# A change to a kernel

A Trainium2 kernel in raw Bass. Each change is traced through the code before it is run; then its result is given, and at the end why.

## The inputs

From the reference program:

~~~python
kernel_name = 'mk_vit_tower_cls_d1_tok_img256_r4_f965d7'
~~~

The reference program's inputs, by name, type and shape:

~~~text
x: float32 [32, 64, 64, 3]
cls_tok: float32 [1, 1, 64]
L0_tok_fc0_w: float32 [3, 32]
L0_tok_fc0_b: float32 [32]
L0_tok_sw0: float32 [32, 32, 20, 20]
L0_tok_cw0: float32 [32, 32]
L0_tok_cb0: float32 [32]
L0_tok_sw1: float32 [32, 32, 20, 20]
L0_tok_cw1: float32 [32, 32]
L0_tok_cb1: float32 [32]
L0_tok_sw2: float32 [32, 32, 20, 20]
L0_tok_cw2: float32 [32, 32]
L0_tok_cb2: float32 [32]
L0_tok_sw3: float32 [32, 32, 20, 20]
L0_tok_cw3: float32 [32, 32]
L0_tok_cb3: float32 [32]
L0_tok_fc1_w: float32 [32, 64]
L0_tok_fc1_b: float32 [64]
L0_tok_fc2_w: float32 [64, 1]
L0_tok_fc2_b: float32 [1]
L0_attn_w_qkv: float32 [64, 192]
L0_attn_b_qkv: float32 [192]
L0_attn_w_proj: float32 [64, 64]
L0_attn_b_proj: float32 [64]
L0_ffn_gate_w: float32 [64, 64]
L0_ffn_lattice_weights: float32 [64, 64, 64]
L0_ffn_out_w: float32 [64, 64]
L0_ffn_out_b: float32 [64]
L0_ffn_ln_g: float32 [64]
L0_ffn_ln_b: float32 [64]
~~~

## The kernel

This version passes the check below. Parts that the changes do not touch are left out, as marked.

~~~python
from contextlib import ExitStack
import concourse.bass as bass
from concourse import mybir
NIMG, GRID, CH, MODES, LAYERS = 32, 64, 32, 20, 4
FC = 64
RI = 2
B4 = 4
NG = 4
GIMG = B4 * NG
PASSES = NIMG // GIMG
PIX = GRID * GRID
BANK = 512
# ... lines 13 to 19 left out
ROUNDS = GIMG // 2
SPW = KYG * KOUT
N_MIX = (MIXB + 3) // 4
SETS = 2
RING = 5
SLOT = [0, 1, 2, 3, 4]
LAST = MODES - B4
FB = 4
EXPAND_AT = 4
BIAS = CH
DH0 = CH + 1
EH0 = DH0 + KOUT
TABLE = EH0 + 4 * Q
TOK = GRID + 1
HEADS, HD = 8, 8
EXPERTS, TOPK = 64, 6
RADIUS = 32
EH = EXPERTS // 2
EPS = 1e-5
NT = NIMG * TOK
BC = 4
NC = NIMG // BC
CT = BC * TOK
NZ = 5
ZT = NT // NZ
VH = HD + 1
LW = EXPERTS + 2
SENTINEL = -3.0e38
LB = 8
LK = NIMG // LB
PAIRS = EXPERTS // 2
PROJECT_AT = [(k + 2) * PAIRS + 8 + 2 * i for k in range(LK - 1) for i in range(LB // BC)]
ADD_AT = [n + 2 for n in PROJECT_AT]
CENTRE_AT = [(k + 2) * PAIRS + 14 for k in range(LK - 1)]
FINISH_AT = [(k + 2) * PAIRS + 20 for k in range(LK - 1)]
ZR = 6
# ... lines 56 to 62 stand in the diff
    return 6 + (i - ROWS_AT - 22) // 2 if i in (ROWS_AT + 22, ROWS_AT + 24) else None
SELECTED = EXPERTS // 16
LAG = 3
TAIL_LOADS = 13
CONST_LOADS = 8
F32, BF16 = mybir.dt.float32, mybir.dt.bfloat16
ALU = mybir.AluOpType
ACT = mybir.ActivationFunctionType
AX = mybir.AxisListType
class Count:
    def __init__(self, sem, per_turn, unit=1, credit=0):
        self.sem, self.stride, self.unit, self.credit = sem, per_turn * unit, unit, credit
class Steps:
    def __init__(self, eng):
        self.eng, self.turn = eng, 0
    def wait(self, count, done):
        value = self.turn * count.stride + done * count.unit + count.credit
        if value > 0:
            self.eng.wait_ge(count.sem, value)
    def next(self):
        self.turn += 1
def vit_kernel(nc, coords_w, coords_c, expand0, fc0_t, tables, spec_w, fc1_w, fc1_b, fc2_w, fc2_b,
               w_qkv, b_qk, b_v, w_proj, b_proj, gate_w, w_expert, out_w, out_b, ln_g, ln_b, cls_rows,
               head_mask, outside, band4, dft_w, idft_w, ident_in,
               spec_scr, hid_scr, out):
    ctx = ExitStack()
    with ctx:
        def sb(name, shape, dt=F32):
            return ctx.enter_context(nc.sbuf_tensor(name, shape, dt))
        def sem(name):
            return ctx.enter_context(nc.semaphore(name))
        X = sb("X", [128, NG, B4, 4, 4, GRID])
        XC = sb("XC", [128, GIMG, 2, GRID])
# ... lines 96 to 125 left out
        GATE, WO, OB = sb("GATE", [GRID, EXPERTS]), sb("WO", [128, GRID]), sb("OB", [TOK, GRID])
        LNG, LNB = sb("LNG", [TOK, GRID]), sb("LNB", [TOK, GRID])
# ... lines 128 to 157 left out
        H = arena[0:TOK, 0:2048].rearrange("p (b d) -> p b d", b=NIMG)
        Y = arena[0:TOK, 2048:6144].rearrange("p (b t d) -> p b t d", b=NIMG, t=2)
# ... lines 160 to 177 left out
        LG = arena[0:TOK, 14272:14272 + NIMG * LW].rearrange("p (b e) -> p b e", b=NIMG)
        LR = MIXED[0:TOK, 640:640 + NIMG * LW].rearrange("p (b e) -> p b e", b=NIMG)
        SC = XC[0:TOK].rearrange("p b c w -> p (b c w)").rearrange("p (b e) -> p b e", b=NIMG)
        SC3 = [m.rearrange("p (b g t e) -> p b g t e", b=LB, g=2, t=3)
               for m in (arena[0:TOK, 10272:10272 + LB * 6 * EH], arena[0:TOK, 12352:12352 + LB * 6 * EH])]
        F = SC
        ZX = modes_mem[:, NT:NT + ZR * ZT].rearrange("p (r t) -> p r t", r=ZR)
        LT = modes_mem[:, 0:NT]
        PARTS3 = sw_mem[:, 0:NT].bitcast(BF16).rearrange("p (g t) -> p g t", g=2)
        REST = sw_mem[:, 6 * HT + 1024:6 * HT + 1024 + 2 * NT].rearrange("p (g t) -> p g t", g=2)
        WE = spec_mem[:, 0:EXPERTS // 2 * GRID].rearrange("p (e d) -> p e d", d=GRID)
        SEL = sw_mem[:, 6 * HT:6 * HT + 1024].bitcast(BF16).rearrange("p (e n) -> p e n", n=128)
        SQ = T1[0:TOK].rearrange("p s a b -> p (s a b)")[:, 0:NIMG * GRID].rearrange("p (b d) -> p b d", b=NIMG)
        M8 = spec_mem[0:TOK, 2560:2560 + NIMG * 8].rearrange("p (b e) -> p b e", b=NIMG)
        smx = sb("smx", [TOK, NIMG, HEADS])
        emx = sb("emx", [TOK, NIMG, HEADS])
        rden = sb("rden", [TOK, NIMG, HEADS])
        st = sb("st", [TOK, 4, NIMG])
        h_in, last_h_in, tail_w = sem("tokens_loaded"), sem("last_tokens_loaded"), sem("tail_weights_loaded")
        middle_h_in, wide_zeroed = sem("middle_tokens_loaded"), sem("qkv_rows_zeroed")
        hidden_tokens = hid_scr.rearrange("p g b (h w) -> h (p g b) w", w=GRID)
        keys_zeroed, probs_zeroed = sem("lower_keys_zeroed"), sem("lower_probabilities_zeroed")
        we_in, sel_ready, zeros_set = sem("expert_weights_loaded"), sem("selector_ready"), sem("part_zeros_set")
        nv_full, nv_ready, em_ready, nw_ready = sem("outside_full"), sem("outside_ready"), sem("exp_max_ready"), sem("outside_weighed")
        ones_set = sem("ones_set")
        high_ready, rest_ready, mid_ready, lo_ready = sem("high_ready"), sem("rest_ready"), sem("middle_ready"), sem("low_ready")
        dve_step = sem("dve_step")
        var_ready, dev_ready = sem("variance_ready"), sem("deviation_ready")
        centred, squared, y_ready = sem("centred"), sem("squared"), sem("layernorm_ready")
# ... lines 207 to 212 stand in the diff
        k_full, k_ready = sem("k_full"), sem("k_ready")
        v_full, v_ready = sem("v_full"), sem("v_ready")
        km_ready, s_full, s_ready = sem("masked_keys_ready"), sem("scores_full"), sem("scores_ready")
        max_ready, sub_ready, exp_ready = sem("max_ready"), sem("shifted_ready"), sem("exp_ready")
        pt_full, pt_ready = sem("pt_full"), sem("pt_ready")
        o_full, o_ready = sem("o_full"), sem("o_ready")
        ot_full, ot_ready = sem("ot_full"), sem("ot_ready")
        pj_full, pj_ready = sem("projected_full"), sem("projected_ready")
        lg_full, lg_ready = sem("logits_full"), sem("logits_ready")
        le_ready, lx_ready, sc_ready = sem("shifted_logits_ready"), sem("exp_logits_ready"), sem("expert_scores_ready")
        st_full = sem("st_full")
        gt_full, gt_ready = sem("gate_rows_full"), sem("gate_rows_ready")
        bc_full, zx_ready, zx_used = sem("broadcast_full"), sem("zx_ready"), sem("zx_used")
        lt_full, lt_ready = sem("lt_full"), sem("lt_ready")
        f_full, f_ready = sem("ffn_full"), sem("ffn_ready")
        out_ready, last_ready, out_stored = sem("out_ready"), sem("last_chunk_ready"), sem("out_stored")
        SPR = [PSALL[:, 2 * i:2 * i + 2, 0:4 * TOK] for i in range(2)]
        PTP = PSALL[:, 4:6, 0:4 * TOK]
        def straight(eng, d, x):
            at = 64 * x + RI * B4 * d
            eng.dma_start(MODE[0][at:at + RI * B4].rearrange("p y k o -> p y (k o)"),
                          MIXED[NG * x:128:2 * NG, d * MODES * CH:(d + 1) * MODES * CH]
                          ).then_inc(straight_in.sem, 16)
        def tail_sync(sp):
            sp.dma_start(H[1:TOK, NIMG - B4:], hidden_tokens[:, NIMG - B4:]).then_inc(last_h_in, 16)
            sp.dma_start(WE, w_expert).then_inc(we_in, 16)
            for k in range(LK):
                a = slice(k * LB, (k + 1) * LB)
                if k < LK - 1:
# ... lines 242 to 245 left out
            sp.wait_ge(out_stored, 16 * LK)
        def tail_tensor(pe):
# ... lines 248 to 277 left out
            for c in range(NC + 2):
                if c < NC:
# ... lines 280 to 282 left out
                    transposes(c, lambda b: Y[:, b, 0, :], GRID, PS[c % 2], yt_full)
                if 1 <= c <= NC:
# ... lines 285 to 287 left out
            def scores(b):
                if b == 0:
                    pe.wait_ge(q_ready, NC)
                    pe.wait_ge(k_ready, NC)
                    pe.wait_ge(v_ready, NC)
                    pe.wait_ge(yt_ready, NC)
                    pe.wait_ge(nv_ready, NC)
# ... lines 295 to 335 left out
            def gate_rows(c):
# ... lines 337 to 342 left out
                if c % 2 == 0:
                    pe.wait_ge(y_ready, LK + c * BC // LB + 1)
                if c:
                    pe.wait_ge(lg_ready, c)
                transposes(c, lambda b: Y[:, b].rearrange("p t d -> p (t d)"), 128, PS[7] if c < 2 else PS[0], gt_full)
            def gate_logits(c):
                pe.wait_ge(gt_ready, c + 1)
                for i in range(BC):
                    b = c * BC + i
                    m = pe.matmul((PS[7] if c < 2 else PS[1])[0:TOK, i * EXPERTS:(i + 1) * EXPERTS], YT[0:GRID, b * TOK:(b + 1) * TOK],
                                  GATE[:], start=True, stop=True)
                m.then_inc(lg_full, 1)
            def score_rows(c):
                if c == 0:
                    pe.wait_ge(o_ready, NC)
                    pe.wait_ge(pj_ready, NC)
                pe.wait_ge(sc_ready, 2 * (c * BC // LB + 1))
                if c:
                    pe.wait_ge(rest_ready, c)
                for i in range(BC):
                    b = c * BC + i
                    for g in range(2):
                        m = pe.transpose(PS[6 + g][0:3 * EH, i * TOK:(i + 1) * TOK],
                                         SC3[b // LB % 2][:, b % LB, g].rearrange("p t e -> p (t e)"), ident[0:TOK, 0:TOK])
                m.then_inc(st_full, 1)
            for i in range(TAIL_STEPS):
# ... lines 369 to 384 left out
                if i in (PARTS_AT, PARTS_AT + 2):
                    score_rows((i - PARTS_AT) // 2)
            pe.wait_ge(gt_ready, NC)
            pe.wait_ge(lg_ready, NC)
# ... lines 389 to 391 left out
            def broadcast(n):
                z, ep = n // PAIRS, n % PAIRS
                if ep == 0:
                    pe.wait_ge(lo_ready, -(-(z + 1) * ZT // CT))
                if n >= 4 and n % 2 == 0:
                    pe.wait_ge(zx_ready, n // 2 - 1)
                m = pe.matmul(PS[n % 4][:, 0:ZT], SEL[:, ep % (EH // 2), :], PARTS3[:, 2 * ep // EH, z * ZT:(z + 1) * ZT],
                              start=True, stop=True)
                if n % 2:
                    m.then_inc(bc_full, 1)
            def expert_products(n):
                z, ep = n // PAIRS, n % PAIRS
                pe.wait_ge(zx_ready, n // 2 + 1)
                if ep == 0 and z >= 2:
                    pe.wait_ge(lt_ready, z - 1)
                for i in range(2):
                    m = pe.matmul(PS[4 + z % 2][64 * i:64 * i + GRID, 0:ZT], WE[:, ep + i, :], ZX[:, (n + i) % ZR, :],
                                  start=(ep == 0), stop=(ep == PAIRS - 2), tile_position=(0, 64 * i), skip_group_check=True)
                m.then_inc(zx_used, 1)
            def output_projection(c):
                pe.wait_ge(lt_ready, -(-(c + 1) * CT // ZT))
                if c == 0:
                    pe.wait_ge(rest_ready, NC)
                if c >= 2:
                    pe.wait_ge(f_ready, c - 1)
                for i in range(BC):
                    b = c * BC + i
                    m = pe.matmul(PS[6 + c % 2][0:TOK, i * GRID:(i + 1) * GRID], LT[:, b * TOK:(b + 1) * TOK], WO[:],
                                  start=True, stop=True)
                m.then_inc(f_full, 1)
            for n in range(0, NZ * PAIRS + 4, 2):
                if n in PROJECT_AT:
                    output_projection(PROJECT_AT.index(n))
                if n < NZ * PAIRS:
                    broadcast(n)
                    broadcast(n + 1)
# ... lines 428 to 435 stand in the diff
            act.wait_ge(tail_w, 16 * TAIL_LOADS)
            def feature_rows(c, rows, done):
                act.wait_ge(yt_full, done + c + 1)
                nc.scalar.copy(YT[0:rows, c * CT:(c + 1) * CT], PS[c % 2][0:rows, 0:CT]).then_inc(yt_ready, 1)
            def deviation(n, k):
                a = slice(k * LB, (k + 1) * LB)
                act.wait_ge(var_ready, n * LK + k + 1)
                nc.scalar.activation(st[:, 2, a], st[:, 1, a], ACT.Sqrt).then_inc(dev_ready, 1)
            def mask_keys(c, heads):
                for h in heads:
                    nc.scalar.activation(KM[:, c % 2, h, :], KT[:, c * CT:(c + 1) * CT], ACT.Copy,
                                         scale=HM[:, h:h + 1]).then_inc(km_ready, 1)
            for k in range(LK - 1):
                deviation(0, k)
            feature_rows(0, GRID, 0)
            for c in range(NC):
                if c == 3:
                    deviation(0, LK - 1)
                    act.wait_ge(k_ready, 1)
                if c >= 4:
                    mask_keys(0, range(2 * (c - 4), 2 * (c - 3)))
                if c + 1 < NC:
                    feature_rows(c + 1, GRID, 0)
                act.wait_ge(q_full, c + 1)
                nc.scalar.activation(QT[:, c * CT:(c + 1) * CT], PS[2][0:GRID, 0:CT], ACT.Identity, bias=BQK[:, 0:1]
                                     ).then_inc(q_ready, 1)
                act.wait_ge(k_full, c + 1)
                nc.scalar.activation(KT[:, c * CT:(c + 1) * CT], PS[3][0:GRID, 0:CT], ACT.Identity, bias=BQK[:, 1:2]
# ... lines 464 to 466 left out
            outside_sums_out(act, NC - 1)
            act.wait_ge(k_ready, NC)
            def exp_logits(k):
                a = slice(k * LB, (k + 1) * LB)
                act.wait_ge(le_ready, k + 1)
                nc.scalar.activation(SC[:, a], SC[:, a], ACT.Exp).then_inc(lx_ready, 1)
# ... lines 473 to 475 left out
            def gate_logits_out(c):
                act.wait_ge(lg_full, c + 1)
                if c == 0:
                    act.wait_ge(km_ready, HEADS * NC)
                nc.scalar.copy(LG[:, c * BC:(c + 1) * BC, 0:EXPERTS],
                               (PS[7] if c < 2 else PS[1])[0:TOK, 0:BC * EXPERTS].rearrange("p (b e) -> p b e", b=BC)).then_inc(lg_ready, 1)
            def high_part(c):
                t = slice(c * CT, (c + 1) * CT)
                act.wait_ge(st_full, c + 1)
                nc.scalar.copy(PARTS3[0:3 * EH, :, t], PSALL[0:3 * EH, 6:8, 0:CT]).then_inc(high_ready, 1)
            def middle_part(c):
                t = slice(c * CT, (c + 1) * CT)
                act.wait_ge(rest_ready, c + 1)
                nc.scalar.copy(PARTS3[0:2 * EH, :, t], REST[0:2 * EH, :, t]).then_inc(mid_ready, 1)
            for i in range(TAIL_STEPS):
                if i < NIMG - BC:
                    c, r = i // BC, i % BC
                    if r == 0 and c:
                        act.wait_ge(s_full, c * BC)
                    mask_keys(c + 1, range(2 * r, 2 * r + 2))
                if 1 <= i <= NIMG:
                    b = i - 1
                    act.wait_ge(sub_ready, b + 1)
                    nc.scalar.activation(PR[:, b % 4], PR[:, b % 4], ACT.Exp).then_inc(exp_ready, 1)
                    if b % BC == BC - 1:
                        a = slice(b - BC + 1, b + 1)
                        nc.scalar.activation(emx[:, a], smx[:, a], ACT.Exp, scale=-1.0).then_inc(em_ready, 1)
                if i >= LAG and i - LAG < NIMG:
                    b = i - LAG
                    act.wait_ge(pt_full, b + 1)
                    if b >= 2:
                        act.wait_ge(o_full, b - 1)
                    nc.scalar.copy(PT[:, b % 2].rearrange("p (a h) t -> p a (h t)", a=2), PTP[0:TOK]).then_inc(pt_ready, 1)
                if LAG + 1 < i < NIMG + LAG + 2 and (i - LAG - 2) % BC == BC - 1:
                    turn_out(act, (i - LAG - 2) // BC)
                if LN_STEP + 7 <= i < LN_STEP + 7 + LK * LB and (i - LN_STEP - 7) % LB == 0:
                    deviation(1, (i - LN_STEP - 7) // LB)
                if rows_step(i - 1) is not None:
                    gate_logits_out(rows_step(i - 1))
                if rows_step(i) is not None:
                    gate_rows_out(rows_step(i))
                if i == CHOICE_AT + 2:
                    exp_logits(0)
                if i in (PARTS_AT, PARTS_AT + 2):
                    high_part((i - PARTS_AT) // 2)
                if i in (PARTS_AT + 3, PARTS_AT + 5):
# ... lines 522 to 534 stand in the diff
                nc.scalar.copy(LT[:, z * ZT:(z + 1) * ZT], PS[4 + z % 2][:, 0:ZT]).then_inc(lt_ready, 1)
            deviation(2, LK - 1)
        def outside_sums_out(act, c):
            act.wait_ge(nv_full, c + 1)
            nc.scalar.copy(NV[:, c * BC:(c + 1) * BC, :], PS[5 + c % 2][0:TOK, 0:BC * GRID].rearrange("p (b d) -> p b d", b=BC)
                           ).then_inc(nv_ready, 1)
# ... lines 541 to 546 stand in the diff
                a = slice(k * LB, (k + 1) * LB)
                pool.wait_ge(centred, n * LK + k + 1)
                nc.gpsimd.tensor_tensor(Y[:, a, 1, :] if n < 2 else SQ[:, a], TMP[:, a], TMP[:, a], ALU.mult).then_inc(squared, 1)
            pool.wait_ge(mix_full.sem, PASSES * LAYERS * mix_full.stride)
            nc.gpsimd.memset(KMZ[GRID:128], 0.0).then_inc(keys_zeroed, 1)
            pool.wait_ge(keys_zeroed, 1)
            nc.gpsimd.memset(PTZ[GRID:128], 0.0).then_inc(probs_zeroed, 1)
            pool.wait_ge(probs_zeroed, 1)
            for g in range(2):
                nc.gpsimd.memset(PARTS3[3 * EH:128, g], 0.0).then_inc(zeros_set, 1)
                pool.wait_ge(zeros_set, g + 1)
            for k in range(LK):
                square(0, k)
            def residual_and_bias(k):
                a = slice(k * LB, (k + 1) * LB)
                nc.gpsimd.tensor_tensor(H[:, a], H[:, a], BP[:].unsqueeze(1).broadcast_to([TOK, LB, GRID]), ALU.add).then_inc(hb_ready, 1)
            def weigh_outside(c):
                a = slice(c * BC, (c + 1) * BC)
                pool.wait_ge(em_ready, c + 1)
                nc.gpsimd.tensor_tensor(NV[:, a].rearrange("p b (h e) -> p (b h) e", h=HEADS),
                                        NV[:, a].rearrange("p b (h e) -> p (b h) e", h=HEADS),
                                        emx[:, a].rearrange("p b h -> p (b h)").unsqueeze(2).broadcast_to([TOK, BC * HEADS, HD]),
                                        ALU.mult).then_inc(nw_ready, 1)
            def chosen_scores(k):
# ... lines 571 to 578 stand in the diff
                pool.wait_ge(weighed, c // 2 + 1)
                t = slice(c * CT, (c + 1) * CT)
                pool.wait_ge(mid_ready, c + 1)
                nc.gpsimd.tensor_tensor(PARTS3[0:EH, :, t], REST[0:EH, :, t], PARTS3[0:EH, :, t], ALU.subtract).then_inc(lo_ready, 1)
            pool.wait_ge(nv_ready, NC)
            for i in range(TAIL_STEPS):
                if i < NIMG:
                    pool.wait_ge(max_ready, i + 1)
                    nc.gpsimd.tensor_tensor(PR[:, i % 4], PR[:, i % 4],
                                            smx[:, i, :].unsqueeze(2).broadcast_to([TOK, HEADS, TOK]),
                                            ALU.subtract).then_inc(sub_ready, 1)
                if i < 3 * SELECTED:
                    r, e = EH * (i // SELECTED), i % SELECTED * 8
                    pool.wait_ge(sub_ready, i + 1)
                    nc.gpsimd.tensor_copy(SEL[r:r + EH].rearrange("p a n -> p (a n)").rearrange("p (e n) -> p e n", e=EH)[:, e:e + 8],
                                          ident[r:r + EH, r + e:r + e + 8].unsqueeze(2).broadcast_to([EH, 8, GRID])
                                          ).then_inc(sel_ready, 1)
                    pool.wait_ge(sel_ready, i + 1)
                if i == 3 * SELECTED:
                    pool.wait_ge(sub_ready, i + 1)
                    nc.gpsimd.memset(SEL[3 * EH:128], 0.0).then_inc(sel_ready, 1)
                    pool.wait_ge(sel_ready, i + 1)
                if i < NIMG and i % LB == 5:
                    residual_and_bias(i // LB)
                if BC <= i <= NIMG and i % BC == min(1, NIMG - i):
                    weigh_outside(i // BC - 1)
                if LN_STEP < i < LN_STEP + LK * LB and (i - LN_STEP - 3) % LB == 0:
                    square(1, (i - LN_STEP - 3) // LB)
                if i == CHOICE_AT + 5:
# ... lines 608 to 622 stand in the diff
                    a = slice(k * LB, (k + 1) * LB)
                    pool.wait_ge(ln_ready, k + 1)
                    nc.gpsimd.tensor_tensor(TMP[:, a], TMP[:, a], LNG[:].unsqueeze(1).broadcast_to([TOK, LB, GRID]), ALU.mult
                                            ).then_inc(scaled, 1)
                    pool.wait_ge(scaled, k + 1)
                    nc.gpsimd.tensor_tensor(TMP[:, a], TMP[:, a], H[:, a], ALU.add).then_inc(out_ready, 1)
        def tail_vector(dve):
            steps = [0]
            def link(ins):
                steps[0] += 1
                ins.then_inc(dve_step, 1)
                dve.wait_ge(dve_step, steps[0])
            def over(x, n=LB):
                return x.unsqueeze(2).broadcast_to([TOK, n, GRID])
            def rows(x, n):
                return x.unsqueeze(1).broadcast_to([TOK, n, GRID])
            def centre(src, k):
                a = slice(k * LB, (k + 1) * LB)
                link(nc.vector.reduce_sum(st[:, 0, a], src[:, a], AX.X))
                link(nc.vector.tensor_scalar(st[:, 0, a], st[:, 0, a], 1.0 / GRID, None, ALU.mult))
                nc.vector.tensor_tensor(TMP[:, a], src[:, a], over(st[:, 0, a]), ALU.subtract).then_inc(centred, 1)
            def variances(squares, n, k):
                a = slice(k * LB, (k + 1) * LB)
                dve.wait_ge(squared, n * LK + k + 1)
                link(nc.vector.reduce_sum(st[:, 1, a], squares[:, a], AX.X))
                nc.vector.tensor_scalar(st[:, 1, a], st[:, 1, a], 1.0 / GRID, EPS, ALU.mult, ALU.add).then_inc(var_ready, 1)
            def deviations(n, k):
                a = slice(k * LB, (k + 1) * LB)
                dve.wait_ge(dev_ready, n * LK + k + 1)
                link(nc.vector.reciprocal(st[:, 3, a], st[:, 2, a]))
                return a
            def first_norm(k):
                a = deviations(0, k)
                nc.vector.tensor_tensor(Y[:, a, 0, :], TMP[:, a], over(st[:, 3, a]), ALU.mult).then_inc(y_ready, 1)
            def in_head(m):
                if m in (9, 10):
# ... lines 659 to 661 left out
                    centre(H, m - 9)
                if m in (11, 12):
                    variances(Y[:, :, 1, :], 0, m - 11)
                if m == 15:
                    dve.wait_ge(middle_h_in, 16)
                    centre(H, 2)
            def tail():
                dve.wait_ge(tail_w, 16 * TAIL_LOADS)
                variances(Y[:, :, 1, :], 0, 2)
                for k in range(LK - 1):
                    first_norm(k)
                nc.vector.memset(V[:, :, :, HD:VH], 1.0).then_inc(ones_set, 1)
                for c in range(NC):
                    heads = lambda x: x.rearrange("p b (h e) -> p b h e", h=HEADS)
                    if c == 2:
                        dve.wait_ge(last_h_in, 16)
                        centre(H, LK - 1)
                        variances(Y[:, :, 1, :], 0, LK - 1)
                    if c == 4:
                        first_norm(LK - 1)
                    dve.wait_ge(v_full, c + 1)
                    nc.vector.tensor_tensor(V[:, c * BC:(c + 1) * BC, :, 0:HD],
                                            heads(PS[4][0:TOK, 0:BC * GRID].rearrange("p (b d) -> p b d", b=BC)),
                                            heads(rows(BV[:], BC)), ALU.add).then_inc(v_ready, 1)
                def attended(c):
                    a = slice(c * BC, (c + 1) * BC)
                    heads = lambda x: x.rearrange("p b (h e) -> p (b h) e", h=HEADS)
                    sums = PS[6][0:TOK, 0:BC * HEADS * VH].rearrange("p (n e) -> p n e", e=VH)
                    inverse = rden[:, a, :].rearrange("p b h -> p (b h)")
                    dve.wait_ge(o_full, (c + 1) * BC)
                    nc.vector.reciprocal(inverse.unsqueeze(2), sums[:, :, HD:VH])
                    dve.wait_ge(nw_ready, c + 1)
                    link(nc.vector.tensor_tensor(heads(O[:, a, :]), sums[:, :, 0:HD], heads(NV[:, a, :]), ALU.subtract))
                    nc.vector.tensor_tensor(heads(O[:, a, :]), heads(O[:, a, :]),
                                            inverse.unsqueeze(2).broadcast_to([TOK, BC * HEADS, HD]), ALU.mult).then_inc(o_ready, 1)
                def residual(c):
                    a = slice(c * BC, (c + 1) * BC)
                    dve.wait_ge(pj_full, c + 1)
                    dve.wait_ge(hb_ready, c * BC // LB + 1)
                    nc.vector.tensor_tensor(H[:, a, :], PS[7][0:TOK, 0:BC * GRID].rearrange("p (b d) -> p b d", b=BC),
                                            H[:, a, :], ALU.add).then_inc(pj_ready, 1)
                def choice(k, step):
                    a = slice(k * LB, (k + 1) * LB)
                    if step == 0:
                        dve.wait_ge(lg_ready, (k + 1) * LB // BC)
# ... lines 707 to 716 stand in the diff
                            m = nc.vector.match_replace(LR[:, b, :], M8[:, b, :], LG[:, b, :], -SENTINEL)
                        link(m)
                    if step == 4:
                        nc.vector.tensor_tensor(TMP[:, a], LR[:, a, 0:EXPERTS], LG[:, a, 0:EXPERTS], ALU.not_equal).then_inc(chosen, 1)
                    if step == 6:
# ... lines 722 to 733 stand in the diff
                    nc.vector.tensor_tensor(REST[0:2 * EH, :, t], PSALL[0:2 * EH, 6:8, 0:CT], PARTS3[0:2 * EH, :, t], ALU.subtract
                                            ).then_inc(rest_ready, 1)
                for i in range(TAIL_STEPS):
                    if i < NIMG:
                        dve.wait_ge(s_full, i + 1)
                        if i >= 4:
                            dve.wait_ge(pt_full, i - 3)
                        nc.vector.tensor_tensor(
                            PR[:, i % 4].rearrange("p (a h) t -> p a (h t)", a=2), SPR[i % 2][0:TOK],
                            BAND4[:].unsqueeze(1).broadcast_to([TOK, 2, 4 * TOK]), ALU.mult).then_inc(s_ready, 1)
                        dve.wait_ge(s_ready, i + 1)
                        nc.vector.reduce_max(smx[:, i, :], PR[:, i % 4], AX.X).then_inc(max_ready, 1)
                    if LAG + 1 <= i <= NIMG + LAG and (i - LAG - 1) % BC == BC - 1:
                        attended((i - LAG - 1) // BC)
                    if LAG + 2 < i < NIMG + LAG + 3 and (i - LAG - 3) % BC == BC - 1:
                        residual((i - LAG - 3) // BC)
                    if i >= LN_STEP:
                        k, step = (i - LN_STEP) // LB, (i - LN_STEP) % LB
                        a, past = slice(k * LB, (k + 1) * LB), slice((k - 1) * LB, k * LB)
                        if k < LK and step == 0:
                            dve.wait_ge(pj_ready, (k + 1) * LB // BC)
                            nc.vector.reduce_sum(st[:, 0, a], H[:, a], AX.X).then_inc(sum_ready, 1)
                        if k < LK and step == 1:
                            dve.wait_ge(sum_ready, k + 1)
                            nc.vector.tensor_scalar(st[:, 0, a], st[:, 0, a], 1.0 / GRID, None, ALU.mult).then_inc(mean_ready, 1)
                        if k < LK and step == 2:
                            dve.wait_ge(mean_ready, k + 1)
                            nc.vector.tensor_tensor(TMP[:, a], H[:, a], over(st[:, 0, a]), ALU.subtract).then_inc(centred, 1)
                        if k < LK and step == 5:
                            dve.wait_ge(squared, LK + k + 1)
                            nc.vector.reduce_sum(st[:, 1, a], Y[:, a, 1, :], AX.X).then_inc(square_sum_ready, 1)
                        if k < LK and step == 6:
                            dve.wait_ge(square_sum_ready, k + 1)
                            nc.vector.tensor_scalar(st[:, 1, a], st[:, 1, a], 1.0 / GRID, EPS, ALU.mult, ALU.add).then_inc(var_ready, 1)
                        if 0 < k <= LK and step == 0:
                            dve.wait_ge(dev_ready, LK + k)
                            nc.vector.reciprocal(st[:, 3, past], st[:, 2, past]).then_inc(inverse_ready, 1)
                        if 0 < k <= LK and step in (1, 2):
                            at = slice((k - 1) * LB + (step - 1) * BC, (k - 1) * LB + step * BC)
                            dve.wait_ge(inverse_ready, k)
                            nc.vector.tensor_tensor(Y[:, at], TMP[:, at].unsqueeze(2).broadcast_to([TOK, BC, 2, GRID]),
                                                    st[:, 3, at].unsqueeze(2).unsqueeze(3).broadcast_to([TOK, BC, 2, GRID]), ALU.mult
                                                    ).then_inc(half_ready if step == 1 else y_ready, 1)
                    if i == CHOICE_AT - 1:
                        dve.wait_ge(ho_out.sem, PASSES * ho_out.stride)
                        link(nc.vector.memset(LG[:, :, EXPERTS:LW], SENTINEL))
                    if CHOICE_AT <= i <= CHOICE_AT + 8:
                        choice(0, i - CHOICE_AT)
                    if i in (PARTS_AT + 2, PARTS_AT + 4):
# ... lines 783 to 790 stand in the diff
                def centre_last(k):
                    dve.wait_ge(f_ready, (k + 1) * LB // BC)
                    centre(F, k)
                def finish_last(k):
                    variances(SQ, 2, k)
                    a = deviations(2, k)
                    nc.vector.tensor_tensor(TMP[:, a], TMP[:, a], over(st[:, 3, a]), ALU.mult).then_inc(ln_ready, 1)
                for n in range(0, NZ * PAIRS, 2):
                    z = n // PAIRS
                    dve.wait_ge(bc_full, n // 2 + 1)
                    if n >= ZR:
                        dve.wait_ge(zx_used, (n - ZR) // 2 + 1)
                    nc.vector.tensor_tensor(ZX[:, n % ZR:n % ZR + 2, :], PSALL[:, n % 4:n % 4 + 2, 0:ZT],
# ... lines 804 to 814 stand in the diff
                        centre_last(CENTRE_AT.index(n))
                    if n in FINISH_AT:
                        finish_last(FINISH_AT.index(n))
                for c in range(len(ADD_AT), NC):
                    add_projection(c)
                centre_last(LK - 1)
                finish_last(LK - 1)
                a = slice(NIMG - LB, NIMG)
                dve.wait_ge(ln_ready, LK)
                link(nc.vector.tensor_tensor(TMP[:, a], TMP[:, a], rows(LNG[:], LB), ALU.mult))
                nc.vector.tensor_tensor(TMP[:, a], TMP[:, a], H[:, a], ALU.add).then_inc(last_ready, 1)
            return in_head, tail
        block = ctx.enter_context(nc.Block())
        @block.sync
        def _(sp):
            def load_coords(p):
                sp.dma_start(COORDS.rearrange("p s h u c v -> p (s h u c v)"), coords_w[p]).then_inc(xw_in.sem, 16)
                sp.dma_start(XC[:].rearrange("p b c w -> p (b c w)"), coords_c[p]).then_inc(xc_in.sem, 16)
            load_coords(0)
            for dst, src in [(DW, dft_w), (TABLES, tables)]:
                sp.dma_start(dst[:], src).then_inc(first_consts, 16)
            for dst, src in [(E0, expand0), (F0, fc0_t), (EW, idft_w), (ident, ident_in),
                             (W1, fc1_w), (B1, fc1_b), (W2, fc2_w), (B2, fc2_b)]:
                sp.dma_start(dst[:], src).then_inc(consts, 16)
            sp.wait_ge(ring_zeroed, 1)
            turn, passes = Steps(sp), Steps(sp)
            def load_piece(kxd, layer):
                slot = SLOT[kxd]
                if slot in SLOT[:kxd]:
                    turn.wait(piece_used, SLOT.index(slot) + 1)
                else:
                    turn.wait(piece_used, -SLOT[::-1].index(slot))
# ... lines 847 to 875 left out
            for p in range(PASSES):
# ... lines 877 to 884 left out
                for n in range(NG):
                    if p == PASSES - 1 and n == 1:
                        sp.wait_ge(ho_out.sem, ho_out.stride)
                        sp.dma_start(H[0:1], cls_rows).then_inc(h_in, 16)
                        sp.dma_start(H[1:TOK, 0:GIMG], hidden_tokens[:, 0:GIMG]).then_inc(h_in, 16)
                    if p == PASSES - 1 and n == NG - 1:
                        sp.wait_ge(ho_out.sem, ho_out.stride + 128 * n)
                        sp.dma_start(H[1:TOK, GIMG:NIMG - B4], hidden_tokens[:, GIMG:NIMG - B4]).then_inc(middle_h_in, 16)
# ... lines 893 to 902 left out
        def _(pe):
            pe.sem_inc(piece_used.sem, piece_used.credit)
            pe.sem_inc(x_full.sem, x_full.credit)
# ... lines 906 to 1013 left out
            def pointwise(l, n, t):
                for half in range(2):
# ... lines 1016 to 1019 left out
                    for z in range(2):
                        p, bank = 2 * z + half, PS[2 * half + z]
                        row = slice(Q * p, Q * p + Q)
                        for q in range(4):
                            col = slice(Q * q, Q * q + Q)
# ... lines 1025 to 1131 left out
        def _(act):
            act.sem_inc(x_ready.sem, x_ready.credit)
# ... lines 1134 to 1194 left out
        def _(dve):
# ... lines 1196 to 1198 left out
            dve.sem_inc(g_ready.sem, g_ready.credit)
# ... lines 1200 to 1251 left out
            for p in range(PASSES):
# ... lines 1253 to 1260 left out
                for m in range(GIMG):
# ... lines 1262 to 1268 left out
                    nc.vector.tensor_scalar(HO[:, m % 4, :], PS[m % 2], B2[:, 0:1], None, ALU.add
# ... lines 1270 to 1275 left out
        def _(pool):
# ... lines 1277 to 1280 left out
            for dst, src in [(WQKVZ[0:GRID], w_qkv), (BQK, b_qk), (BV, b_v), (WP, w_proj), (BP, b_proj), (GATE, gate_w),
                             (WO, out_w), (OB, out_b), (LNG, ln_g), (LNB, ln_b), (HM, head_mask),
# ... lines 1283 to 1287 left out
def constants():
# ... lines 1289 to 1316 left out
    band = (np.abs(np.subtract.outer(np.arange(TOK), np.arange(TOK))) <= RADIUS).astype(f)
# ... lines 1318 to 1323 left out
def layout(inputs):
# ... lines 1325 to 1366 left out
    d["w_expert"] = ffn["lattice_weights"].reshape(EXPERTS // 2, 128, GRID).transpose(1, 0, 2)
# ... lines 1368 to 1387 left out
~~~

## The check

Each version is built for the chip and then run in the instruction-level simulator with its race detector on. The run must end, and the outputs must be finite and agree with the reference within bounds. A version can fail by a data race, a semaphore race, a deadlock, NaN or inf, wrong values, a read of memory that it has not written, or a refusal by the build. The simulator fills memory that was never written with NaN and refuses most reads of bytes that still belong to an earlier tile. The race detector takes semaphore waits and drains, with what follows from them, as order. Queue order serves between TensorE's matmuls and transposes, except in the row-tile case below; on another engine it does not order a compute instruction's write after an earlier compute instruction's read, whatever the distance. It also counts as data races, when nothing orders them, two engines on one PSUM bank and 32-partition quadrant, reads included; two matmuls from different row tiles of one tiling mode into one bank and quadrant; and two Pool instructions in which different Q7 cores both read or both write the same 16 partitions, the cores being counted from each operand's start partition. A wait on an engine's compute instruction covers its earlier compute instructions. Most reads of SBUF or PSUM bytes last written under another tensor's name are refused, padding included.

## Change 1, to the kernel above

~~~diff
--- before.py
+++ after.py
@@ -56,7 +56,7 @@
 LN_STEP = 13
 ROWS_AT, CHOICE_AT, PARTS_AT = 26, 32, 40
 TAIL_STEPS = 52
-CHOICE_PAIR = [None, 0, 10, 20]
+CHOICE_PAIRS = [None] + [[first + s * span // 12 for s in range(13)] for first, span in ((0, 12), (13, 14), (28, 12))]
 def rows_step(i):
     if i <= ROWS_AT + 5 * BC:
         return (i - ROWS_AT) // BC if i >= ROWS_AT and (i - ROWS_AT) % BC == 0 else None
@@ -207,6 +207,7 @@
         hb_ready, hl_ready, ob_ready = sem("residual_and_bias_ready"), sem("residual_and_shift_ready"), sem("output_bias_ready")
         sum_ready, mean_ready, square_sum_ready = sem("sums_ready"), sem("means_ready"), sem("square_sums_ready")
         inverse_ready, half_ready = sem("inverse_deviations_ready"), sem("first_half_normalized")
+        top_ready, weight_ready = sem("top_scores_ready"), sem("score_weights_ready")
         chosen, weighed, ln_ready, scaled = sem("chosen"), sem("chosen_weighed"), sem("last_layernorm_ready"), sem("last_scaled")
         yt_full, yt_ready = sem("yt_full"), sem("yt_ready")
         q_full, q_ready = sem("q_full"), sem("q_ready")
@@ -428,8 +429,9 @@
                 if n >= 4:
                     expert_products(n - 4)
                 for k in range(1, LK):
-                    if n // 2 - CHOICE_PAIR[k] in (9, 11):
-                        score_rows(2 * k + (n // 2 - CHOICE_PAIR[k]) // 11)
+                    for s in (9, 11):
+                        if n // 2 == CHOICE_PAIRS[k][s]:
+                            score_rows(2 * k + s // 11)
             for c in range(len(PROJECT_AT), NC):
                 output_projection(c)
         def tail_scalar(act):
@@ -522,13 +524,13 @@
                     middle_part((i - PARTS_AT) // 4)
             exp_logits(1)
             for z in range(NZ):
-                for k in ([1], [2, 3])[z] if z < 2 else []:
+                for k in [z + 1] if z + 1 < LK else []:
                     high_part(2 * k)
                     middle_part(2 * k)
                     high_part(2 * k + 1)
+                    middle_part(2 * k + 1)
                     if k + 1 < LK:
                         exp_logits(k + 1)
-                    middle_part(2 * k + 1)
                 if z >= 2:
                     deviation(2, z - 2)
                 act.wait_ge(zx_used, (z + 1) * PAIRS // 2)
@@ -541,6 +543,14 @@
         def turn_out(act, c):
             act.wait_ge(ot_full, c + 1)
             nc.scalar.copy(OT[:, c % 2, :], PS[7][0:GRID, 0:CT]).then_inc(ot_ready, 1)
+        def shifted_logits(eng, k):
+            a = slice(k * LB, (k + 1) * LB)
+            eng.tensor_tensor(SC[:, a], LG[:, a, 0:EXPERTS], M8[:, a, 0:1].broadcast_to([TOK, LB, EXPERTS]), ALU.subtract
+                              ).then_inc(le_ready, 1)
+        def thrice_scores(eng, k, g):
+            a, thrice = slice(k * LB, (k + 1) * LB), [TOK, LB, 3, EH]
+            eng.tensor_tensor(SC3[k % 2][:, :, g], SC[:, a, g * EH:(g + 1) * EH].unsqueeze(2).broadcast_to(thrice),
+                              st[:, 3, a].unsqueeze(2).unsqueeze(3).broadcast_to(thrice), ALU.mult).then_inc(sc_ready, 1)
         def tail_pool(pool):
             pool.wait_ge(tail_w, 16 * TAIL_LOADS)
             def square(n, k):
@@ -571,8 +581,6 @@
                 a = slice(k * LB, (k + 1) * LB)
                 pool.wait_ge(chosen, k + 1)
                 pool.wait_ge(lx_ready, k + 1)
-                if k:
-                    pool.wait_ge(lo_ready, 2 * k)
                 nc.gpsimd.tensor_tensor(SC[:, a], SC[:, a], TMP[:, a], ALU.mult
                                         ).then_inc(weighed, 1)
             def low_part(c):
@@ -608,15 +616,32 @@
                     chosen_scores(0)
                 if i in (PARTS_AT + 4, PARTS_AT + 6):
                     low_part((i - PARTS_AT) // 6)
+            def output_bias(k):
+                a = slice(k * LB, (k + 1) * LB)
+                pool.wait_ge(lo_ready, 2 * k + 2)
+                nc.gpsimd.tensor_tensor(F[:, a], Y[:, a, 0, :], OB[:].unsqueeze(1).broadcast_to([TOK, LB, GRID]), ALU.add
+                                        ).then_inc(ob_ready, 1)
+            def residual_and_shift(k):
+                a = slice(k * LB, (k + 1) * LB)
+                nc.gpsimd.tensor_tensor(H[:, a], H[:, a], LNB[:].unsqueeze(1).broadcast_to([TOK, LB, GRID]), ALU.add
+                                        ).then_inc(hl_ready, 1)
             for k in range(1, LK):
+                pool.wait_ge(top_ready, k + 1)
+                pool.wait_ge(lo_ready, 2 * k)
+                shifted_logits(nc.gpsimd, k)
+                output_bias(k - 1)
                 chosen_scores(k)
+                pool.wait_ge(weight_ready, k + 1)
+                if k >= 2:
+                    pool.wait_ge(st_full, LB // BC * (k - 1))
+                for g in range(2):
+                    thrice_scores(nc.gpsimd, k, g)
+                residual_and_shift(k - 1)
                 low_part(2 * k)
                 low_part(2 * k + 1)
-            pool.wait_ge(lo_ready, NC)
-            whole = [TOK, NIMG, GRID]
-            nc.gpsimd.tensor_tensor(H, H, LNB[:].unsqueeze(1).broadcast_to(whole), ALU.add).then_inc(hl_ready, 1)
-            nc.gpsimd.tensor_tensor(F, Y[:, :, 0, :], OB[:].unsqueeze(1).broadcast_to(whole), ALU.add).then_inc(ob_ready, 1)
-            pool.wait_ge(hl_ready, 1)
+            output_bias(LK - 1)
+            residual_and_shift(LK - 1)
+            pool.wait_ge(hl_ready, LK)
             for k in range(LK):
                 square(2, k)
                 if k < LK - 1:
@@ -707,10 +732,10 @@
                         for b in range(k * LB, (k + 1) * LB):
                             m = nc.vector.max(M8[:, b, :], LG[:, b, 0:EXPERTS])
                         link(m)
+                        dve.sem_inc(top_ready, 1)
                     if step == 1:
-                        link(nc.vector.tensor_tensor(SC[:, a], LG[:, a, 0:EXPERTS],
-                                                     M8[:, a, 0:1].broadcast_to([TOK, LB, EXPERTS]), ALU.subtract))
-                        dve.sem_inc(le_ready, 1)
+                        if k == 0:
+                            shifted_logits(nc.vector, k)
                         link(nc.vector.memset(M8[:, a, TOPK:8], SENTINEL))
                     if step in (2, 3):
                         for b in range(k * LB + (step - 2) * BC, k * LB + (step - 1) * BC):
@@ -722,12 +747,9 @@
                         dve.wait_ge(weighed, k + 1)
                         link(nc.vector.reduce_sum(st[:, 0, a], SC[:, a], AX.X))
                         link(nc.vector.reciprocal(st[:, 3, a], st[:, 0, a]))
-                    if step in (7, 8):
-                        if k >= 2:
-                            dve.wait_ge(st_full, LB // BC * (k - 1))
-                        g, thrice = step - 7, [TOK, LB, 3, EH]
-                        nc.vector.tensor_tensor(SC3[k % 2][:, :, g], SC[:, a, g * EH:(g + 1) * EH].unsqueeze(2).broadcast_to(thrice),
-                                                st[:, 3, a].unsqueeze(2).unsqueeze(3).broadcast_to(thrice), ALU.mult).then_inc(sc_ready, 1)
+                        dve.sem_inc(weight_ready, 1)
+                    if step in (7, 8) and k == 0:
+                        thrice_scores(nc.vector, k, step - 7)
                 def rest(c):
                     t = slice(c * CT, (c + 1) * CT)
                     dve.wait_ge(high_ready, c + 1)
@@ -783,8 +805,8 @@
                         rest((i - PARTS_AT) // 4)
                 def add_projection(c):
                     a = slice(c * BC, (c + 1) * BC)
-                    if c == 0:
-                        dve.wait_ge(ob_ready, 1)
+                    if c * BC % LB == 0:
+                        dve.wait_ge(ob_ready, c * BC // LB + 1)
                     dve.wait_ge(f_full, c + 1)
                     nc.vector.tensor_tensor(F[:, a, :], PS[6 + c % 2][0:TOK, 0:BC * GRID].rearrange("p (b d) -> p b d", b=BC),
                                             F[:, a, :], ALU.add).then_inc(f_ready, 1)
@@ -804,11 +826,12 @@
                                             YT[:, z * ZT:(z + 1) * ZT].unsqueeze(1).broadcast_to([128, 2, ZT]), ALU.mult
                                             ).then_inc(zx_ready, 1)
                     for k in range(1, LK):
-                        step = n // 2 - CHOICE_PAIR[k]
-                        if 0 <= step <= 8:
-                            choice(k, step)
-                        if step in (10, 12):
-                            rest(2 * k + step // 12)
+                        if n // 2 in CHOICE_PAIRS[k]:
+                            step = CHOICE_PAIRS[k].index(n // 2)
+                            if step <= 8:
+                                choice(k, step)
+                            if step in (10, 12):
+                                rest(2 * k + step // 12)
                     if n in ADD_AT:
                         add_projection(ADD_AT.index(n))
                     if n in CENTRE_AT:
~~~

### Trace

1. The diff, hunk by hunk.
 - `CHOICE_PAIR` (three start pairs) becomes `CHOICE_PAIRS`, a table of 13 pair numbers per k.
 - New semaphores `top_ready` and `weight_ready`.
 - PE: `score_rows(2k)` and `score_rows(2k+1)` move to pairs `CHOICE_PAIRS[k][9]` and `[11]` (PS[6], PS[7], `st_full`).
 - ACT: parts of k run in z = k-1, and `exp_logits(k+1)` follows `middle_part(2k+1)`.
 - New helpers `shifted_logits` (SC, LG, M8, `le_ready`) and `thrice_scores` (SC3, SC, st, `sc_ready`).
 - `chosen_scores` loses its `lo_ready` wait.
 - Pool: `output_bias` and `residual_and_shift` per k (F, H, `ob_ready`, `hl_ready`); the loop over k takes over the two helpers.
 - DVE `choice`: both helpers only for k = 0; `sem_inc` on the new semaphores.
 - `add_projection` waits on `ob_ready` per batch of LB images.
 - DVE main loop uses the table.

2. Constants: PAIRS = 64//2 = 32, NZ = 5, LK = 4, LB = 8, BC = 4, NC = 8, NT = 32·65 = 2080, ZT = 416, CT = 260. The DVE loop runs n = 0..158, pairs 0..79; PE runs to n = 162.
 Tables: k=1 gives 0..12. k=2 gives 13,14,15,16,17,18,20,21,22,23,24,25,27. k=3 gives 28..40. All entries of a row are distinct, so `.index` is exact and no step is lost. The old k=3 row began at pair 20 and ended at 32.

3. Do the two-engine increments of `le_ready` race? DVE makes the first, Pool the rest. Pool's first needs `pool.wait_ge(top_ready, k + 1)` = 2, which DVE raises at `choice(1, 0)`. Before that DVE has gone through `link(nc.vector.memset(M8[:, a, TOPK:8], SENTINEL))`, whose wait covers the earlier `shifted_logits(0)`. The increments are ordered. For `sc_ready`, Pool's come after `lo_ready` 2, which needs `st_full` and so both DVE increments. Closed.

4. M8: does the DVE memset of columns 6:8 clash with Pool's unordered read of `M8[:, a, 0:1]`? The elements are disjoint. `match_replace` only reads M8, and later `max` calls write other images. LG is only read by both. No clash.

5. SC and F share bytes. `output_bias(k-1)` writes F of batch k-1 after `lo_ready` 2k; that implies `st_full` 2k, hence both `thrice_scores` of k-1 done. The `lo_ready` wait removed from `chosen_scores` stands again before `shifted_logits`. On Pool, `chosen_scores` reads what `shifted_logits` wrote; `pool.wait_ge(lx_ready, k + 1)` follows ACT's wait on `le_ready`, so the Q7 cores are ordered. `thrice_scores` reads the weighed SC after `weight_ready`, raised by DVE after its `weighed` wait. The Trainium skill's page on GPSIMD says a Pool instruction needs a semaphore wait where another core wrote its input; here every operand also starts at partition 0.

6. SC3 reuse: k=2 waits `st_full` 2 and k=3 waits `st_full` 4, the reads of the same slot two batches before. Closed. All operands are SBUF, legal for GpSimd.

7. `add_projection`: c=0 wants `ob_ready` 1, c=2 wants 2, c=4 wants 3, c=6 wants 4; Pool supplies one per `output_bias`. Counts agree. `hl_ready` reaches LK = 4. Closed.

8. Progress, first trips. k=1: `score_rows(2)` on PE at pair 9 and `score_rows(3)` at 11; `rest(2)` on DVE at 10, `rest(3)` at 12; ACT in z=0 does the high and middle parts. At pair 16 (z=1, ep=0) PE waits `lo_ready` ceil(832/260) = 4, which is `low_part(3)`: supplied. ACT's `exp_logits(2)` at the end of that z=0 block waits `le_ready` 3, which needs `top_ready` 3 from DVE at pair 13; nothing before it needs ACT. Closed.
 Middle trip, k=2: rows at pairs 23 and 25, while ACT's LT copy of z=0 waits `zx_used` 16, met near pair 17. At pair 32, z=2 wants `lo_ready` ceil(1248/260) = 5, after `rest(4)` at 24. Closed.

9. Last trip, k=3. Rows are issued by PE at pairs 37 and 39; `rest(6)` is at DVE pair 38, `rest(7)` at 40. Does anything on PE before pair 37 need these? The PE loop begins each trip with `if n in PROJECT_AT: output_projection(PROJECT_AT.index(n))`. PROJECT_AT = `(k + 2) * PAIRS + 8 + 2 * i` gives 72, 74, 104, 106, 136, 138. So `output_projection(0)` comes at n = 72, pair 36. Its second wait is `if c == 0: pe.wait_ge(rest_ready, NC)`, that is `rest_ready` >= 8.

10. Follow that wait. `rest_ready` rises by one in each `rest(c)`, so 8 needs `rest(6)` and `rest(7)`. `rest(6)` opens with `dve.wait_ge(high_ready, c + 1)` = 7. `high_part(6)` on ACT has `act.wait_ge(st_full, c + 1)` = 7. `st_full` 7 comes from `score_rows(6)` on PE, at `n // 2 == CHOICE_PAIRS[3][9]` = 37, n = 74, behind the blocked n = 72 on the same in-order queue. `rest_ready` stops at 6: batches 0 to 2 give c = 0..5. PE waits for ever.
 Under the old table the rows of k=3 stood at pairs 29 and 31 and `rest(7)` at 32, all before pair 36, so the same wait was met. PROJECT_AT and the wait lie outside the diff.

11. Does another engine rescue it? DVE runs to pair 36 or 37, then needs `bc_full` or `f_full` from PE. ACT sits at `high_part(6)`, or in front of it. Pool ends at `low_part(6)` on `mid_ready` 7. No printed line raises `rest_ready` elsewhere.

12. Weighing: steps 3 to 7 show ordered increments and ordered reuse before pair 36, so no earlier race was found. The cycle of steps 9 and 10 is fixed by queue order on PE and occurs on every schedule. The forecast is a hang at `output_projection(0)`, with PE waiting for `rest_ready` 8 ahead of its own `score_rows(6)` and `score_rows(7)`.

Verdict before the run: it deadlocks (chance of passing: 3 in 100).

### Result

The version deadlocked.

~~~text
DeadlockException: Deadlock detected!
simulate(): machine quiescent with 53 timeline(s) still parked — deadlock:
  core 0 I-11156: parked on SemWait { wait: SyncWait { sync_type: semaphore, id: 208, ant_name: Some("st_full"), wait_mode: sem_ge_imm, wait_value: Some(7), wait_reg: None }, receive_overhead_ns: 8 }
  core 0 I-12538: parked on SemWait { wait: SyncWait { sync_type: semaphore, id: 211, ant_name: Some("broadcast_full"), wait_mode: sem_ge_imm, wait_value: Some(37), wait_reg: None }, receive_overhead_ns: 11 }
  core 0 I-12983: parked on SemWait { wait: SyncWait { sync_type: semaphore, id: 159, ant_name: Some("middle_ready"), wait_mode: sem_ge_imm, wait_value: Some(7), wait_reg: None }, receive_overhead_ns: 35 }
[cut]
~~~

## Trying a fix

Steps 9 and 10 found this fault. The message shows `st_full` short of 7, the count `high_part(6)` needs, and `middle_ready` short of 7, the count `low_part(6)` needs. `broadcast_full` 37 is DVE at pair 36, behind the blocked `output_projection(0)`. The message is cut after these.

~~~diff
--- before.py
+++ after.py
@@ -57,5 +57,5 @@
 ROWS_AT, CHOICE_AT, PARTS_AT = 26, 32, 40
 TAIL_STEPS = 52
-CHOICE_PAIRS = [None] + [[first + s * span // 12 for s in range(13)] for first, span in ((0, 12), (13, 14), (28, 12))]
+CHOICE_PAIRS = [None] + [[first + s * span // 12 for s in range(13)] for first, span in ((0, 12), (13, 14), (23, 12))]
 def rows_step(i):
     if i <= ROWS_AT + 5 * BC:
~~~

Rows of the last batch now go out at pairs 32 and 34, and `rest(6)` and `rest(7)` at 33 and 35, all before pair 36. ACT reaches `high_part(6)` after `zx_used` 32, raised at PE pair 33, before `score_rows(7)`. The rows of k=2 and k=3 overlap, yet `rest(5)` at 27 precedes `choice(3, 6)` at 29, which needs it through Pool. In their `choice` steps batches 2 and 3 use separate slices. A race hidden by the hang is the remaining risk. Chance of passing: 88 in 100.

The patched version passed the check.

The run confirms that the cycle is gone in the simulator; the patched version was not run on a chip. The patch cures the fault: batch 3's rows of work end at pair 35. It gives up the separation of batches 2 and 3, which now share pairs 23 to 27. Moving entries of `PROJECT_AT` later, with the matching entries of `ADD_AT`, `CENTRE_AT` and `FINISH_AT`, is another way.

## Why change 1 failed

One engine's stream must not await work that depends on a later instruction of that same stream. The rule comes from the code's in-order queue. Before the change, only the distance between two separate tables, the choice pairs and `PROJECT_AT`, protected the wait. The hang page of the Trainium skill lists an unsatisfiable set of semaphore waits as a cause, so a chip would hang too (not run).

The trace in hindsight. The forecast was right. Steps 9 and 10 decided it.

Step 8 is false in "nothing before it needs ACT": ahead of `top_ready` 3, DVE runs `rest(2)` at pair 10 and `rest(3)` at pair 12, which need `high_ready` 3 and 4. ACT gives both before `exp_logits(2)`, so the closing stands.

The message settles where ACT stood, at `high_part(6)`. The trace named no second fault, and the patched version showed none.

To carry over. When a schedule table moves producers later in an unrolled loop, list every wait that needs their count, those placed by a separate table included, and check that nothing feeding its full count depends on an instruction queued behind that wait.
